# A change to a kernel

A Trainium2 kernel in raw Bass. Each change is traced through the code before it is run; then its result is given, and at the end why.

## The inputs

From the reference program:

~~~python
kernel_name = 'mk_adaln_d1_jaxref_r4_47b42b'
~~~

The reference program's inputs, by name, type and shape:

~~~text
L0_attn_input_: float32 [4, 512, 512]
L0_attn_in_proj_w: float32 [3136, 512]
L0_attn_conv1d_weight: float32 [2048, 1, 4]
L0_attn_conv1d_bias: float32 [2048]
L0_attn_z_bias: float32 [1024]
L0_attn_D: float32 [64]
L0_attn_out_proj_w: float32 [512, 1024]
L0_ffn_weight: float32 [512, 512]
L0_ffn_bias: float32 [512]
L0_c: float32 [4, 512]
L0_wmod: float32 [512, 3072]
~~~

## The kernel

This version passes the check below. Parts that the changes do not touch are left out, as marked.

~~~python
from contextlib import ExitStack
import concourse.bass as bass
from concourse import mybir
F32 = mybir.dt.float32
F32R = mybir.dt.float32r
ALU = mybir.AluOpType
ACT = mybir.ActivationFunctionType
P = 128
NB, L, D = 4, 512, 512
DI, NG, NS, NH = 1024, 8, 64, 64
HD = DI // NH
HG = NH // NG
KC = D // P
Q = 128
NC = L // Q
GP = NG // 2
NT = 6
KS = 4
BIG = 16384.0
DT_MAX = 87.0
EPS = 1e-5
R_MASK, R_NEG, R_POS, R_ALL = 0, 64, 80, 96
GROUPS = [[0, 1], [2, 3]] + [[m] for m in range(4, 18)]
FS = [1, 3, 6, 9, 12, 15]
W_SLOT = {n: n + 4 for n in range(10)}
PREP = 1
class Step:
    def __init__(self, gp, b):
        self.gp, self.b = gp, b
    def n(self, per_step, off):
        return self.gp * (4 * per_step) + (per_step * self.b + off)
    def next(self):
        return Step(self.gp, self.b + 1) if self.b < 3 else Step(self.gp + 1, 0)
    def prev(self):
        return Step(self.gp, self.b - 1) if self.b else Step(self.gp - 1, 3)
    @property
    def par(self):
        return self.b % 2
def wait(eng, sem, count):
    if not isinstance(count, int) or count > 0:
        eng.wait_ge(sem, count)
class Shared:
    pass
def adaln_kernel(nc, x, w_in, conv_w, conv_b, z_bias, d_skip, w_out, w_ffn, b_ffn, cond, w_mod, out):
    with ExitStack() as ctx:
        s = Shared()
        def sb(name, shape, dt=F32):
            return ctx.enter_context(nc.sbuf_tensor(name, shape, dt))
        s.bank = [ctx.enter_context(nc.psum_tensor(f"bank{i}", [P, 512], F32)) for i in range(8)]
# ... lines 50 to 52 left out
        s.y_d = nc.dram_tensor("y_scratch", (NG * P, NB * L), F32).ap()
        s.ea_d = nc.dram_tensor("ea_scratch", (NB * NH, L), F32).ap()
        s.dd_d = nc.dram_tensor("dd_scratch", (NB * NH, L), F32).ap()
        s.a_d = nc.dram_tensor("a_scratch", (2, NB * NH, L), F32).ap()
        s.na_d = nc.dram_tensor("na_scratch", (2, NB * NH, L), F32).ap()
        s.cd_d = nc.dram_tensor("cd_scratch", (NH, NB * NC), F32).ap()
        s.g_d = nc.dram_tensor("gate_scratch", (2, NB, D), F32).ap()
        with ExitStack() as main_ctx:
            def sbm(name, shape, dt=F32):
                return main_ctx.enter_context(nc.sbuf_tensor(name, shape, dt))
# ... lines 63 to 73 left out
def tile_rows(gp, t):
    if t < 2:
        return (2 * gp + t) * P
    if t < 4:
        return gp * P + (DI if t == 2 else DI + NG * NS)
    return (2 * gp + t - 4) * P + DI + 2 * NG * NS
def prologue(nc, s, x, w_in, conv_w, conv_b, z_bias, d_skip, cond, w_mod):
    with ExitStack() as ctx:
        def sb(name, shape, dt=F32):
            return ctx.enter_context(nc.sbuf_tensor("p_" + name, shape, dt))
        def sem(name):
            return ctx.enter_context(nc.semaphore("p_" + name))
# ... lines 86 to 89 left out
        st, mv, rstd = sb("st", [P, 2, 6]), sb("mv", [P, 2, 2]), sb("rstd", [P, 2, 2])
# ... lines 91 to 114 left out
        N_SMALL = 2 * 16 + GP + 2
        A_DD, A_SUM, A_PARTS, A_END, A_EA, A_ALL = 23, 25, 29, 30, 31, 31
        SEC = [1, 0, 4, 3, 2, 5]
        MOD_BANK = [6, 7, 0, 1]
# ... lines 119 to 218 left out
        def _(dve):
# ... lines 220 to 230 left out
            def modulation(n):
                dve.wait_ge(mod_pe, n + 1)
                dve.tensor_scalar(s.mod_t[:, n, :, :],
                                  s.bank[MOD_BANK[n]][:, 0:KC * NB].rearrange("p (k b) -> p k b", k=KC),
                                  1.0 - n % 2, None, ALU.add).then_inc(mod_ready, 1)
            def statistics(i):
                dve.wait_ge(d_x[i % 4], 16 * (i // 4 + 1))
                dve.bn_stats(st[:, i % 2, :], xt[:, i % 4, :]).then_inc(ln_bn, 1)
                dve.wait_ge(ln_bn, i + 1)
                if i >= 2:
                    dve.wait_ge(ln_rs, i - 1)
                    dve.wait_ge(ln_n, i - 1)
                dve.bn_aggr(mv[:, i % 2, :], st[:, i % 2, :]).then_inc(ln_st, 1)
            def normalize(i):
                dve.wait_ge(ln_rs, i + 1)
                if i >= 2:
                    dve.wait_ge(t_pe, i - 1)
                dve.tensor_scalar(xn[:, i % 2, :], xt[:, i % 4, :], mv[:, i % 2, 0:1], rstd[:, i % 2, 1:2],
                                  ALU.subtract, ALU.mult).then_inc(ln_n, 1)
            def split(b, k):
                n = b * KC + k
                dve.wait_ge(h_act, n + 1)
                dve.tensor_copy(s.h_hi[:, b, k, :], hf[:, n % 2, :]).then_inc(h_hi, 1)
                dve.wait_ge(h_hi, n + 1)
                dve.tensor_tensor(s.h_lo[:, b, k, :], hf[:, n % 2, :], s.h_hi[:, b, k, :].bitcast(F32),
                                  ALU.subtract).then_inc(h_lo, 1)
# ... lines 257 to 271 left out
            def link(ins):
                count[0] += 1
                ins.then_inc(a_v, 1)
                dve.wait_ge(a_v, count[0])
# ... lines 276 to 325 left out
            dve.wait_ge(gate_v, 2)
            dve.tensor_scalar(rsg[:, :, :], rsg[:, :, :], -1.0, None, ALU.add).then_inc(gate_v, 1)
            dve.tensor_scalar(rabs[:, 0, :], rabs[:, 0, :], 0.25, 0.5, ALU.max, ALU.mult).then_inc(gate_v, 1)
            dve.tensor_scalar(rabs[:, 1, :], rabs[:, 1, :], 0.25, None, ALU.max).then_inc(gate_v, 1)
            dve.wait_ge(gate_v, 5)
            for n in range(2):
                dve.tensor_tensor(rows[:, n, :], rsg[:, n, :], rabs[:, n, :], ALU.mult).then_inc(gate_ready, 1)
            for n in range(2 * NT):
                t, hh = n // 2, n % 2
                dve.wait_ge(w_act, n + 1)
                dve.tensor_tensor(s.w_lo[:, t, 2 * hh:2 * hh + 2, :],
                                  s.bank[hh][:, 0:2 * P].rearrange("p (k r) -> p k r", k=2),
                                  s.w_hi[:, t, 2 * hh:2 * hh + 2, :].bitcast(F32), ALU.subtract).then_inc(w_dve, 1)
        @block.scalar
        def _(act):
# ... lines 341 to 357 left out
            act.activation(wa_hi[:, :, 64:128], s.bank[5][:, 0:KC * NH].rearrange("p (k h) -> p k h", k=KC),
                           ACT.Copy).then_inc(wa_act, 1)
            act.wait_ge(mod_ready, 2)
            for n in range(NB * KC):
# ... lines 362 to 382 left out
            for n in range(2 * NT):
                t, hh = n // 2, n % 2
                act.wait_ge(wt_pe, n + 1)
                act.activation(s.w_hi[:, t, 2 * hh:2 * hh + 2, :],
                               s.bank[hh][:, 0:2 * P].rearrange("p (k r) -> p k r", k=2), ACT.Copy).then_inc(w_act, 1)
        @block.tensor
        def _(pe):
# ... lines 390 to 394 left out
            def section(n):
                pe.wait_ge(d_wm[n % 2], 16 * (n // 2 + 1))
                for m in range(KC):
                    for k in range(KC):
                        ins = pe.matmul(s.bank[MOD_BANK[n]][:, m * NB:(m + 1) * NB],
                                        wm[:, n % 2, k, m * P:(m + 1) * P], scT[:, k, :],
                                        start=(k == 0), stop=(k == KC - 1))
                ins.then_inc(mod_pe, 1)
# ... lines 403 to 452 left out
                    pe.wait_ge(w_dve, n - 1)
                for k in range(2):
                    ins = pe.transpose(s.bank[hh][:, k * P:(k + 1) * P],
                                       wraw[:, t % 2, (2 * hh + k) * P:(2 * hh + k + 1) * P], s.ident[:, :])
                ins.then_inc(wt_pe, 1)
def halves_before(b, k):
    if b < 2:
        return 0
    return max(0, min(10, k - 4)) if b == 2 else 10 + min(2, k)
def main_part(nc, s, w_in):
    with ExitStack() as ctx:
        def sb(name, shape, dt=F32):
            return ctx.enter_context(nc.sbuf_tensor("m_" + name, shape, dt))
        def sem(name):
            return ctx.enter_context(nc.semaphore("m_" + name))
        wraw = sb("wraw", [P, 2, D])
        gcs = sb("gcs", [P, 22])
        cd = sb("cd", [P, GP, HG, NB * NC])
        cv, th = sb("cv", [P, 2, L]), sb("th", [P, 2, L])
        xs, gate = sb("xs", [P, 2, 2, L]), sb("gate", [P, 2, 2, L])
        Bt = sb("Bt", [P, 2, L])
        Ct = sb("Ct", [P, 2, 2, L])
        ea, dd = sb("ea", [P, 2, 2, L]), sb("dd", [P, 2, 2, L])
        E, M = sb("E", [P, 4, 4 * Q]), sb("M", [P, 4, 4 * Q])
        Gm = sb("Gm", [P, 2, Q])
        Xp = sb("Xp", [P, 2, 2 * HG, 32])
        Xw = sb("Xw", [P, 2, HG * HD])
        BTs = sb("BTs", [P, P])
        S, S1 = sb("S", [P, HG * HD]), sb("S1", [P, HG * HD])
        ytmp, y1 = sb("ytmp", [P, 2, Q]), sb("y1", [P, 2, 2, L])
        t1 = sb("t1", [P, 2, L])
        A, DB, YB, GB, SB = s.bank[0:2], s.bank[2:4], s.bank[4:6], s.bank[6], s.bank[7]
        cd_ready, zeroed, gcs_ready = sem("cd_ready"), sem("zeroed"), sem("gcs_ready")
        rl_ready, eb_ready, wraw_ready = ([sem(f"{n}{i}") for i in range(2)] for n in ("rl_ready", "eb_ready", "wraw_ready"))
        in_done, lin_done, tap_done, conv_done, tanh_done, silu_done = (
            sem(n) for n in ("in_done", "lin_done", "tap_done", "conv_done", "tanh_done", "silu_done"))
        d_done, exp_done, prep_done, gm_done, m_done, yd_done = (
            sem(n) for n in ("d_done", "exp_done", "prep_done", "gm_done", "m_done", "yd_done"))
        bt_done, bt_read, xp_done, xw_done, st_done, s_part, s_new, yo_done = (
            sem(n) for n in ("bt_done", "bt_read", "xp_done", "xw_done", "st_done", "s_part", "s_new", "yo_done"))
        yo_scaled, y1_done, t1_done, t2_done, y_out, y_stored = (
            sem(n) for n in ("yo_scaled", "y1_done", "t1_done", "t2_done", "y_out", "y_stored"))
        w_pe, w_hi_done, w_lo_done = sem("w_pe"), sem("w_hi_done"), sem("w_lo_done")
        block = ctx.enter_context(nc.Block())
        def run(eng, step):
            for b in range(4):
                step(Step(0, b))
            with eng.Fori(1, GP - 1) as gp:
                for b in range(4):
                    step(Step(gp, b))
            for b in range(4):
                step(Step(GP - 1, b))
        def last(st):
            return isinstance(st.gp, int) and st.gp == GP - 1
        def ahead(st):
            return not (last(st) and st.b == 3)
        def nxt(st, c, by=1):
            return (st, c + by) if c + by < NC else (st.next(), c + by - NC)
        def tok(c):
            return slice(c * Q, (c + 1) * Q)
        @block.sync
        def _(sp):
# ... lines 515 to 520 left out
            def load_decays(st, c):
                for h in range(HG):
                    sp.dma_start(s.R[R_POS + h:R_ALL:HG, c % 2, :, h * Q:(h + 1) * Q].bitcast(F32),
                                 a_v[:, st.b, st.gp, :, h, tok(c)]).then_inc(rl_ready[c % 2], 16)
                for r in range(2):
                    sp.dma_start(s.Lm[R_NEG + r * HG:R_NEG + (r + 1) * HG, c % 2, :, :].bitcast(F32),
                                 na_v[r, st.b, st.gp, :, :, tok(c)].rearrange("q h t -> h q t"))\
                      .then_inc(rl_ready[c % 2], 16)
            def load_scales(st):
                for q in range(2):
                    for dst, src in ((ea, ea_v), (dd, dd_v)):
                        for_heads = src[st.b, st.gp, q].unsqueeze(1).broadcast_to([HG, HD, L])
                        sp.dma_start(dst[:, st.par, q, :], for_heads).then_inc(eb_ready[st.par], 16)
            def load_weights(gp, t):
                for_pair = w_rows(gp, t)
                sp.dma_start(wraw[:, t % 2, :], for_pair).then_inc(wraw_ready[t % 2], 16)
# ... lines 537 to 539 left out
            def w_rows(gp, t):
                return w_x[gp, t] if t < 2 else w_bc[t - 2, gp] if t < 4 else w_z[gp, t - 4]
            def step(st):
                for c in range(NC):
                    j4 = st.n(16, 4 * c)
                    st2, c2 = nxt(st, c, 2)
                    if ahead(st) or c < 2:
                        sp.wait_ge(d_done, j4 + 4)
                        load_decays(st2, c2)
                    if c == 1:
                        if not (isinstance(st.gp, int) and st.gp == 0 and st.b == 0):
                            store(st.prev())
                        if ahead(st):
                            load_scales(st.next())
                    if not last(st):
                        if st.b == 1 and c == 2:
                            wait(sp, w_pe, st.gp * 12)
                            load_weights(st.gp + 1, 0)
                            load_weights(st.gp + 1, 1)
                        if st.b == 2 and c in (1, 2):
                            for t in (2 * c, 2 * c + 1):
                                sp.wait_ge(w_pe, st.gp * 12 + (2 * t - 2))
                                load_weights(st.gp + 1, t)
            def store(st):
                sp.wait_ge(y_out, st.n(1, 1))
                sp.dma_start(y_v[st.gp][:, :, st.b * L:(st.b + 1) * L], t1[:, :, :]).then_inc(y_stored, 16)
            for q in range(2):
                sp.dma_start(cd[64 * q:64 * q + 64, :, :, :],
                             cd_v[q].unsqueeze(0).broadcast_to([NS, GP, HG, NB * NC])).then_inc(cd_ready, 16)
# ... lines 569 to 575 left out
        def _(pe):
            def project(st, m):
                t, part = m // 3, m % 3
                if part == 0:
                    if st.b == 0 and not (isinstance(st.gp, int) and st.gp == 0):
                        pe.wait_ge(w_lo_done, st.gp * 12 + (2 * t + 2 - 12))
                    if t < 2:
                        wait(pe, lin_done, st.n(6, t - 1))
                    else:
                        pe.wait_ge(conv_done, st.n(4, t - 1))
                for n in range(4 * part, 4 * part + 4):
                    k, w, h = n // 3, (s.w_hi, s.w_hi, s.w_lo)[n % 3], (s.h_hi, s.h_lo, s.h_hi)[n % 3]
                    ins = pe.matmul(A[t % 2][:, :], w[:, t, k, :], h[:, st.b, k, :], start=(n == 0), stop=(n == 11))
                if part == 2:
                    ins.then_inc(in_done, 1)
            def decays(st, c, sl):
                q, hh = sl // 2, sl % 2
                if sl == 0:
                    pe.wait_ge(rl_ready[c % 2], st.n(2 * 160, (c // 2 + 1) * 160))
                wait(pe, exp_done, st.n(16, 4 * c + sl - 1))
                pe.matmul(DB[sl % 2][:, :], s.Lm[:, c % 2, q, :], s.R[:, c % 2, q, hh * 512:(hh + 1) * 512],
                          start=True, stop=True).then_inc(d_done, 1)
            def prepare(st, c):
                if c == 0:
                    pe.wait_ge(silu_done, st.n(6, 4))
                wait(pe, gm_done, st.n(4, c))
                for q in range(2):
                    pe.transpose(GB[:, q * P:(q + 1) * P], xs[:, st.par, q, tok(c)], s.ident[:, :])
                pe.matmul(GB[:, 256:512], Bt[:, st.par, tok(c)], Ct[:, st.par, :, tok(c)],
                          start=True, stop=True).then_inc(prep_done, 1)
                if c < 3:
                    wait(pe, s_new, st.n(3, c))
                    pe.transpose(SB[:, 0:P], Bt[:, st.par, tok(c)], s.ident[:, :]).then_inc(bt_done, 1)
            def weights(gp, n):
                t, hh = n // 2, n % 2
                if hh == 0:
                    pe.wait_ge(wraw_ready[t % 2], gp * 48 + 16 * (t // 2 + 1))
                for k in range(2):
                    ins = pe.transpose(SB[:, 256 + k * P:256 + (k + 1) * P],
                                       wraw[:, t % 2, (2 * hh + k) * P:(2 * hh + k + 1) * P], s.ident[:, :])
                ins.then_inc(w_pe, 1)
            def step(st):
                nx = st.next()
                for k in range(16):
                    c, sl = k // 4, k % 4
                    stn, cn = nxt(st, c)
                    if sl == 0 and c < 3:
                        pe.wait_ge(xw_done, st.n(3, c + 1))
                        pe.wait_ge(bt_read, st.n(3, c + 1))
                        if halves_before(st.b, k) and not last(st):
                            pe.wait_ge(w_lo_done, st.gp * 12 + halves_before(st.b, k))
                        for q in range(2):
                            ins = pe.matmul(SB[64 * q:64 * q + 64, P:2 * P], BTs[:, 64 * q:64 * q + 64], Xw[:, q, :],
                                            start=True, stop=True)
                        ins.then_inc(st_done, 1)
                    if sl == 0:
                        wait(pe, y1_done, st.n(4, c - 1))
                    if sl == 0 and c > 0:
                        pe.wait_ge(s_new, st.n(3, c))
                        pe.matmul(YB[c % 2][:, 256:512], S[:, :], Ct[:, st.par, :, tok(c)],
                                  start=True, stop=True).then_inc(yo_done, 1)
                    if ahead(st) or c < 3:
                        decays(stn, cn, sl)
                    pe.wait_ge(m_done, st.n(16, 4 * c + sl + 1))
                    if sl == 0:
                        pe.wait_ge(xp_done, st.n(4, c + 1))
                    q = sl // 2
                    for hh in range(4):
                        h = 4 * (sl % 2) + hh
                        j = h // 2
                        ins = pe.matmul(YB[c % 2][32 * j:32 * j + 32, q * Q:(q + 1) * Q], Xp[:, c % 2, q * HG + h, :],
                                        M[:, sl, hh * Q:(hh + 1) * Q], start=(h % 2 == 0), stop=(h % 2 == 1))
                    ins.then_inc(yd_done, 1)
                    if ahead(st):
                        for m in GROUPS[k]:
                            project(nx, m)
                    if sl == PREP and (ahead(st) or c < 3):
                        if halves_before(st.b, k) and not last(st):
                            pe.wait_ge(w_lo_done, st.gp * 12 + halves_before(st.b, k))
                        prepare(stn, cn)
                    n = halves_before(st.b, k)
                    if halves_before(st.b, k + 1) > n and not last(st):
                        pe.wait_ge(bt_read, st.n(3, bt_count(c, sl)))
                        wait(pe, s_new, st.n(3, min(c + 1, 3)))
                        wait(pe, w_lo_done, st.gp * 12 + n)
                        weights(st.gp, n)
            def bt_count(c, sl):
                own = min(c + 1, 3) if sl < PREP else min(c + 2, 3)
                return 4 if c == 3 and sl >= PREP else own
            for m in range(18):
                project(Step(0, 0), m)
# ... lines 667 to 671 left out
        def _(act):
            def linear(st, t):
                act.wait_ge(in_done, st.n(6, t + 1))
                wait(act, silu_done, st.n(6, t - 1))
                act.wait_ge(gcs_ready, st.gp + 1)
                o = t * (KS + 1)
                scale, bias = (gcs[:, o + KS - 1:o + KS], gcs[:, o + KS:o + KS + 1]) if t < 4 else (1.0, gcs[:, 16 + t:17 + t])
                act.activation(cv[:, t % 2, :], A[t % 2][:, :], ACT.Identity, scale=scale, bias=bias).then_inc(lin_done, 1)
            def tanh(st, t):
                if t < 4:
                    act.wait_ge(conv_done, st.n(4, t + 1))
                else:
                    act.wait_ge(lin_done, st.n(6, t + 1))
                act.activation(th[:, t % 2, :], cv[:, t % 2, :], ACT.Tanh, scale=0.5).then_inc(tanh_done, 1)
            def exponent(st, c, sl):
                act.wait_ge(d_done, st.n(16, 4 * c + sl + 1))
                wait(act, m_done, st.n(16, 4 * c + sl - 3))
                act.activation(E[:, sl, :], DB[sl % 2][:, :], ACT.Exp).then_inc(exp_done, 1)
            def spread(st, c):
                act.wait_ge(prep_done, st.n(4, c + 1))
                wait(act, yd_done, st.n(16, 4 * (c - 1)))
                wait(act, xw_done, st.n(3, c - 1) if c else st.n(3, 0))
                out = Xp[:, c % 2, :, :].rearrange("p (j e) (m d) -> p j (e m) d", e=2, d=HD)[:, :, 0:4:3, :]
                act.activation(out, GB[:, 0:256].rearrange("p (j e d) -> p j e d", e=2, d=HD), ACT.Copy)\
                   .then_inc(xp_done, 1)
                if c < 3:
                    act.wait_ge(bt_done, st.n(3, c + 1))
                    wait(act, st_done, st.n(3, c))
                    act.activation(BTs[:, :], SB[:, 0:P], ACT.Copy).then_inc(bt_read, 1)
            def step(st):
                nx = st.next()
                for k in range(16):
                    c, sl = k // 4, k % 4
                    stn, cn = nxt(st, c)
                    if ahead(st) or c < 3:
                        exponent(stn, cn, sl)
                    for t in range(NT):
                        if FS[t] + 1 == k and ahead(st):
                            tanh(nx, t)
                        if FS[t] + 1 == k + 16 and not first(st):
                            tanh(st, t)
                    for t in range(NT):
                        if FS[t] == k and ahead(st):
                            linear(nx, t)
                    if sl == PREP and (ahead(st) or c < 3):
                        spread(stn, cn)
                    n = halves_before(st.b, k)
                    if halves_before(st.b, k + 1) > n and not last(st):
                        act.wait_ge(w_pe, st.gp * 12 + n + 1)
                        act.activation(s.w_hi[:, n // 2, 2 * (n % 2):2 * (n % 2) + 2, :],
                                       SB[:, 256:512].rearrange("p (k r) -> p k r", k=2), ACT.Copy).then_inc(w_hi_done, 1)
            def first(st):
                return isinstance(st.gp, int) and st.gp == 0 and st.b == 0
            for t in range(NT):
                linear(Step(0, 0), t)
                tanh(Step(0, 0), t)
            act.wait_ge(zeroed, 1)
            for sl in range(4):
# ... lines 730 to 733 left out
        def _(dve):
            def convolve(st, t):
                dve.wait_ge(lin_done, st.n(6, t + 1))
                for k in range(KS - 2, -1, -1):
                    lag, o = KS - 1 - k, t * (KS + 1) + k
                    if lag > 1:
                        dve.wait_ge(tap_done, st.n(8, 2 * t + lag - 1))
                    ins = dve.scalar_tensor_tensor(out=cv[:, t % 2, lag:], in0=A[t % 2][:, 0:L - lag],
                                                   scalar=gcs[:, o:o + 1], in1=cv[:, t % 2, lag:],
                                                   op0=ALU.mult, op1=ALU.add)
                    ins.then_inc(conv_done if k == 0 else tap_done, 1)
            def silu(st, t):
                dve.wait_ge(tanh_done, st.n(6, t + 1))
# ... lines 747 to 757 left out
                dve.scalar_tensor_tensor(out=dst, in0=th[:, t % 2, :], scalar=1.0, in1=cv[:, t % 2, :],
                                         op0=ALU.add, op1=ALU.mult).then_inc(silu_done, 1)
            def causal(st, c):
                dve.wait_ge(xp_done, st.n(4, c + 1))
                wait(dve, m_done, st.n(16, 4 * c))
                dve.tensor_tensor(Gm[:, :, :], GB[:, 256:512].rearrange("p (q s) -> p q s", q=2),
                                  s.tri[:, :].unsqueeze(1).broadcast_to([P, 2, Q]), ALU.mult).then_inc(gm_done, 1)
            def mix(st, c, sl):
                dve.wait_ge(exp_done, st.n(16, 4 * c + sl + 1))
                dve.wait_ge(gm_done, st.n(4, c + 1))
                wait(dve, yd_done, st.n(16, 4 * c + sl - 3))
                dve.tensor_tensor(M[:, sl, :].rearrange("p (h s) -> p h s", h=4),
                                  E[:, sl, :].rearrange("p (h s) -> p h s", h=4),
                                  Gm[:, sl // 2, :].unsqueeze(1).broadcast_to([P, 4, Q]), ALU.mult).then_inc(m_done, 1)
            def collect(st, c):
                dve.wait_ge(yd_done, st.n(16, 4 * c + 4))
                own = YB[c % 2][:, 0:256].rearrange("p (q s) -> p q s", q=2)
                if c == 0:
                    wait(dve, y_out, st.n(1, -1))
                    dve.tensor_copy(y1[:, st.par, :, tok(c)], own).then_inc(y1_done, 1)
                    return
                dve.wait_ge(yo_done, st.n(3, c))
                dve.wait_ge(eb_ready[st.par], st_eb(st))
                wait(dve, y1_done, st.n(4, c))
                dve.tensor_tensor(ytmp[:, :, :], YB[c % 2][:, 256:512].rearrange("p (q s) -> p q s", q=2),
                                  ea[:, st.par, :, tok(c)], ALU.mult).then_inc(yo_scaled, 1)
                dve.wait_ge(yo_scaled, st.n(3, c))
                dve.tensor_tensor(y1[:, st.par, :, tok(c)], own, ytmp[:, :, :], ALU.add).then_inc(y1_done, 1)
            def update(st, c):
                dve.wait_ge(st_done, st.n(3, c + 1))
                if c == 0:
                    wait(dve, yo_done, st.n(3, 0))
                    dve.tensor_copy(S[:, :], SB[:, P:2 * P]).then_inc(s_new, 1)
                    return
                dve.wait_ge(s_new, st.n(3, c))
                dve.tensor_tensor(S1[:, :].rearrange("p (h d) -> p h d", h=HG), S[:, :].rearrange("p (h d) -> p h d", h=HG),
                                  cd[:, st.gp, :, st.b * NC + c].unsqueeze(2).broadcast_to([P, HG, HD]),
                                  ALU.mult).then_inc(s_part, 1)
                dve.wait_ge(s_part, st.n(2, c))
                dve.wait_ge(yo_done, st.n(3, c))
                dve.tensor_tensor(S[:, :], S1[:, :], SB[:, P:2 * P], ALU.add).then_inc(s_new, 1)
            def step(st):
                nx = st.next()
                for k in range(16):
                    c, sl = k // 4, k % 4
                    stn, cn = nxt(st, c)
                    more = ahead(st) or c < 3
                    if sl == 0 and not (first(st) and c == 0):
                        collect(st, c - 1) if c else collect(st.prev(), 3)
                    if sl == 0 and c < 3:
                        update(st, c)
                    if sl == PREP + 1 and more:
                        causal(stn, cn)
                        mix(stn, cn, 0)
                        mix(stn, cn, 1)
                    if sl == PREP + 2 and more:
                        mix(stn, cn, 2)
                        mix(stn, cn, 3)
                    for t in range(NT):
                        if FS[t] + 2 == k and ahead(st):
                            silu(nx, t)
                        if FS[t] + 2 == k + 16 and not first(st):
                            silu(st, t)
                    for t in range(4):
                        if FS[t] == k and ahead(st):
                            convolve(nx, t)
                    n = halves_before(st.b, k)
                    if halves_before(st.b, k + 1) > n and not last(st):
                        w = slice(2 * (n % 2), 2 * (n % 2) + 2)
                        dve.wait_ge(w_hi_done, st.gp * 12 + n + 1)
                        dve.tensor_tensor(s.w_lo[:, n // 2, w, :], SB[:, 256:512].rearrange("p (k r) -> p k r", k=2),
                                          s.w_hi[:, n // 2, w, :].bitcast(F32), ALU.subtract).then_inc(w_lo_done, 1)
            def first(st):
                return isinstance(st.gp, int) and st.gp == 0 and st.b == 0
            def st_eb(st):
                return st.gp * 128 + 64 * (st.b // 2 + 1)
            dve.memset(Ct[:, :, :, :], 0.0)
            dve.memset(Xp[:, :, :, :], 0.0).then_inc(zeroed, 1)
# ... lines 836 to 848 left out
        def _(pool):
            def constants(gp):
                pool.tensor_copy(gcs[:, :], s.gpc[:, gp, :]).then_inc(gcs_ready, 1)
            def weigh(st, c):
                pool.wait_ge(xp_done, st.n(4, c + 1))
                wait(pool, st_done, st.n(3, c))
                src = Xp[:, c % 2, :, :].rearrange("p (j e) (m d) -> p j (e m) d", e=2, d=HD)[:, :, 0:4:3, :]
                w = s.wend[:, st.gp, st.b, c, :].rearrange("p (j e) -> p j e", e=2).unsqueeze(3).broadcast_to([P, HG, 2, HD])
                pool.tensor_tensor(Xw[:, :, :].rearrange("p q (j e d) -> p (q j) e d", e=2, d=HD), src, w,
                                   ALU.mult).then_inc(xw_done, 1)
            def skip(st):
                pool.wait_ge(silu_done, st.n(6, 2))
                pool.wait_ge(eb_ready[st.par], st.gp * 128 + 64 * (st.b // 2 + 1))
                wait(pool, y_stored, st.n(16, 0))
                pool.tensor_tensor(t1[:, :, :], xs[:, st.par, :, :], dd[:, st.par, :, :], ALU.mult).then_inc(t1_done, 1)
            def finish(st):
                pool.wait_ge(y1_done, st.n(4, 4))
                pool.wait_ge(t1_done, st.n(1, 1))
                pool.tensor_tensor(t1[:, :, :], t1[:, :, :], y1[:, st.par, :, :], ALU.add).then_inc(t2_done, 1)
                pool.wait_ge(t2_done, st.n(1, 1))
                pool.wait_ge(silu_done, st.n(6, 6))
                pool.tensor_tensor(t1[:, :, :], t1[:, :, :], gate[:, st.par, :, :], ALU.mult).then_inc(y_out, 1)
            def step(st):
                for c in range(NC):
                    if c == 0:
                        if st.b == 3 and not last(st):
                            pool.wait_ge(lin_done, st.n(6, 6))
                            pool.wait_ge(conv_done, st.n(4, 4))
                            constants(st.gp + 1)
                        if not (isinstance(st.gp, int) and st.gp == 0 and st.b == 0):
                            finish(st.prev())
                    if c == 1:
                        skip(st)
                    stn, cn = nxt(st, c)
                    if cn < 3 and (ahead(st) or c < 3):
                        weigh(stn, cn)
            constants(0)
            weigh(Step(0, 0), 0)
            run(pool, step)
            finish(Step(GP - 1, 3))
def tail_part(nc, s, x, w_out, w_ffn, b_ffn, out):
    with ExitStack() as ctx:
        def sb(name, shape, dt=F32):
            return ctx.enter_context(nc.sbuf_tensor("t_" + name, shape, dt))
        def sem(name):
            return ctx.enter_context(nc.semaphore("t_" + name))
        KI, TT = DI // P, L // P
# ... lines 896 to 909 left out
        st_, mv, rstd = sb("st", [P, 2, 6]), sb("mv", [P, 2, 2]), sb("rstd", [P, 2, 2])
# ... lines 911 to 913 left out
        OB, TB, FB, WB = s.bank[0:2], s.bank[2:4], s.bank[4:6], s.bank[6:8]
# ... lines 915 to 917 left out
        w_pe, w_act, w_dve, sg_half = sem("w_pe"), sem("w_act"), sem("w_dve"), sem("sg_half")
        al_pe, al_done, g_done = sem("al_pe"), sem("al_done"), sem("g_done")
        yhi_done, ylo_done, op_done = sem("yhi_done"), sem("ylo_done"), sem("op_done")
        gated, x2_done, bn_done, st_done, eps_done, rs_done, xn_done = (
            sem(n) for n in ("gated", "x2_done", "bn_done", "st_done", "eps_done", "rs_done", "xn_done"))
# ... lines 923 to 925 left out
        NW = 8 + 4
        def run(eng, step):
            for t in range(TT):
                step(Step(0, t))
            with eng.Fori(1, NB - 1) as b:
                for t in range(TT):
                    step(Step(b, t))
            for t in range(TT):
                step(Step(NB - 1, t))
        def is_last(st):
            return isinstance(st.gp, int) and st.gp == NB - 1 and st.b == TT - 1
        def two_more(st):
            return not (isinstance(st.gp, int) and st.gp == NB - 1 and st.b >= TT - 2)
        def two_back(st):
            return not (isinstance(st.gp, int) and st.gp == 0 and st.b < 2)
        def is_first(st):
            return isinstance(st.gp, int) and st.gp == 0 and st.b == 0
        @block.sync
        def _(sp):
# ... lines 945 to 947 left out
            def load(st):
                sp.dma_start(yt[:, st.b, :, :], y_v[st.gp, st.b]).then_inc(d_y[st.b], 16)
                sp.dma_start(xt[:, st.b, :], x_v[st.gp, st.b]).then_inc(d_x[st.b], 16)
            def store(st):
                sp.wait_ge(o_done, st.n(1, 1))
                sp.dma_start(o_v[st.gp, st.b], o[:, st.b % 2, :]).then_inc(d_out[st.b % 2], 16)
            def step(st):
                if not (isinstance(st.gp, int) and st.gp == NB - 1):
                    sp.wait_ge(ylo_done, st.n(1, 1))
                    sp.wait_ge(x2_done, st.n(1, 1))
                    load(Step(st.gp + 1, st.b))
                if not is_first(st):
                    store(st.prev())
# ... lines 961 to 963 left out
            for r in range(2, 4):
                sp.wait_ge(w_pe, 2 * r - 2)
                sp.dma_start(wo_raw[:, r % 2, :], w_out[r * P:(r + 1) * P, :]).then_inc(d_wo[r % 2], 16)
            load(Step(0, 1))
            for r in range(4):
                if r >= 2:
                    sp.wait_ge(w_pe, 8 + r - 1)
                sp.dma_start(wf_raw[:, r % 2, :], w_ffn[r * P:(r + 1) * P, :]).then_inc(d_wf[r % 2], 16)
            for t in range(2, TT):
# ... lines 973 to 978 left out
        def _(act):
# ... lines 980 to 982 left out
            act.dma_start(bias[:, :], b_ffn.rearrange("(o n) -> o n", o=1).broadcast_to([P, D])).then_inc(d_g, 16)
            def split(st):
                act.wait_ge(d_y[st.b], st.gp * 16 + 16)
                wait(act, op_done, st.n(1, -1))
                act.activation(y_hi[:, st.b % 2, :, :], yt[:, st.b, :, :], ACT.Copy).then_inc(yhi_done, 1)
            def step(st):
                act.wait_ge(ylo_done, st.n(1, 1))
                if two_more(st):
                    split(st.next().next())
                act.wait_ge(w_act, NW)
                act.wait_ge(tr_done, st.n(1, 1))
                wait(act, hlo_done, st.n(1, -1))
                for k in range(KC):
                    ins = act.activation(hf[:, st.b % 2, k, :], TB[st.b % 2][:, k * P:(k + 1) * P], ACT.Identity,
                                         scale=s.mod_t[:, 2, k, st.gp].unsqueeze(1), bias=s.mod_t[:, 3, k, st.gp].unsqueeze(1))
                ins.then_inc(hf_done, 1)
            for n in range(8):
                r, hh = n // 2, n % 2
                act.wait_ge(w_pe, n + 1)
                act.activation(wo_hi[:, 4 * hh:4 * hh + 4, r * P:(r + 1) * P],
                               WB[hh][:, :].rearrange("p (k e) -> p k e", k=4), ACT.Copy).then_inc(w_act, 1)
            split(Step(0, 0))
            split(Step(0, 1))
            for r in range(4):
                act.wait_ge(w_pe, 8 + r + 1)
                act.activation(absw[:, :, r * P:(r + 1) * P], WB[r % 2][:, :].rearrange("p (k e) -> p k e", k=4),
                               ACT.Abs).then_inc(w_act, 1)
            run(act, step)
        @block.gpsimd
        def _(pool):
            pool.memset(ones[:, :], 1.0).then_inc(konst, 1)
            pool.memset(half[:, :], -0.5).then_inc(konst, 1)
            pool.memset(eps[:, :], EPS).then_inc(konst, 1)
            def split(st):
                pool.wait_ge(yhi_done, st.n(1, 1))
                pool.tensor_tensor(y_lo[:, st.b % 2, :, :], yt[:, st.b, :, :], y_hi[:, st.b % 2, :, :].bitcast(F32),
                                   ALU.subtract).then_inc(ylo_done, 1)
            def step(st):
                pool.wait_ge(st_done, st.n(1, 1))
                pool.tensor_tensor(rstd[:, st.b % 2, 0:1], mv[:, st.b % 2, 1:2], eps[:, :], ALU.add).then_inc(eps_done, 1)
                pool.wait_ge(eps_done, st.n(1, 1))
                pool.tensor_tensor(rstd[:, st.b % 2, 1:2], rstd[:, st.b % 2, 0:1], half[:, :], ALU.pow).then_inc(rs_done, 1)
                if two_more(st):
                    split(st.next().next())
                pool.wait_ge(g_done, 2)
                pool.wait_ge(x2_done, st.n(1, 1))
                wait(pool, o_done, st.n(1, -1))
                pool.tensor_tensor(f1[:, st.b % 2, :], x2[:, st.b, :], gbias[:, st.gp, :], ALU.add).then_inc(res_done, 1)
            pool.wait_ge(konst, 3)
            split(Step(0, 0))
# ... lines 1033 to 1042 left out
        def _(dve):
            def residual(st):
# ... lines 1045 to 1049 left out
                wait(dve, res_done, st.n(1, -3))
                dve.tensor_tensor(x2[:, st.b, :], att[:, st.b % 2, :], xt[:, st.b, :], ALU.add).then_inc(x2_done, 1)
                dve.wait_ge(x2_done, st.n(1, 1))
                dve.bn_stats(st_[:, st.b % 2, :], x2[:, st.b, :]).then_inc(bn_done, 1)
# ... lines 1054 to 1057 left out
            def normalize(st):
                dve.wait_ge(rs_done, st.n(1, 1))
                wait(dve, tr_done, st.n(1, -1))
                dve.tensor_scalar(xn[:, st.b % 2, :], x2[:, st.b, :], mv[:, st.b % 2, 0:1], rstd[:, st.b % 2, 1:2],
                                  ALU.subtract, ALU.mult).then_inc(xn_done, 1)
            def split(st):
                dve.wait_ge(hf_done, st.n(1, 1))
                wait(dve, ffn_done, st.n(1, -1))
                dve.tensor_copy(h_hi[:, st.b % 2, :, :], hf[:, st.b % 2, :, :]).then_inc(hhi_done, 1)
                dve.wait_ge(hhi_done, st.n(1, 1))
                dve.tensor_tensor(h_lo[:, st.b % 2, :, :], hf[:, st.b % 2, :, :], h_hi[:, st.b % 2, :, :].bitcast(F32),
                                  ALU.subtract).then_inc(hlo_done, 1)
            def finish(st):
                dve.wait_ge(ffn_done, st.n(1, 1))
                if st.b >= 2:
                    dve.wait_ge(d_out[st.b % 2], st.gp * 32 + 16)
                elif not (isinstance(st.gp, int) and st.gp == 0):
                    dve.wait_ge(d_out[st.b % 2], st.gp * 32)
                dve.tensor_tensor(o[:, st.b % 2, :], FB[st.b % 2][:, :], gsc[:, st.gp, :], ALU.mult).then_inc(f1_done, 1)
                dve.wait_ge(f1_done, st.n(1, 1))
                dve.wait_ge(res_done, st.n(1, 1))
                dve.tensor_tensor(o[:, st.b % 2, :], o[:, st.b % 2, :], f1[:, st.b % 2, :], ALU.add).then_inc(o_done, 1)
            def step(st):
                residual(st)
                if two_back(st):
                    finish(st.prev().prev())
                normalize(st)
                if not is_first(st):
                    split(st.prev())
# ... lines 1087 to 1109 left out
            def project(st):
                pe.wait_ge(ylo_done, st.n(1, 1))
                wait(pe, gated, st.n(1, -1))
                i = st.b % 2
                for k in range(KI):
                    for n, (y, w) in enumerate(((y_hi, wo_hi), (y_lo, wo_hi), (y_hi, wo_lo))):
                        ins = pe.matmul(OB[i][:, :], y[:, i, k, :], w[:, k, :], start=(k == 0 and n == 0),
                                        stop=(k == KI - 1 and n == 2))
                ins.then_inc(op_done, 1)
            def turn(st):
                i = st.b % 2
                pe.wait_ge(xn_done, st.n(1, 1))
                wait(pe, hf_done, st.n(1, -1))
                for k in range(KC):
                    ins = pe.transpose(TB[i][:, k * P:(k + 1) * P], xn[:, i, k * P:(k + 1) * P], s.ident[:, :])
                ins.then_inc(tr_done, 1)
            def linear(st):
                i = st.b % 2
                pe.wait_ge(hlo_done, st.n(1, 1))
                wait(pe, f1_done, st.n(1, -1))
                for k in range(KC):
                    for n, h in enumerate((h_hi, h_lo)):
                        ins = pe.matmul(FB[i][:, :], h[:, i, k, :], sign[:, k, :], start=(k == 0 and n == 0),
                                        stop=(k == KC - 1 and n == 1))
                ins.then_inc(ffn_done, 1)
            def step(st):
                if not is_last(st):
                    project(st.next())
                turn(st)
                if not is_first(st):
                    linear(st.prev())
# ... lines 1141 to 1162 left out
_INS = ['L0_attn_input_', 'L0_attn_in_proj_w', 'L0_attn_conv1d_weight', 'L0_attn_conv1d_bias', 'L0_attn_z_bias',
        'L0_attn_D', 'L0_attn_out_proj_w', 'L0_ffn_weight', 'L0_ffn_bias', 'L0_c', 'L0_wmod']
_OUTS = [((NB, L, D), 'float32')]
def kernel(**inputs):
# ... lines 1167 to 1172 left out
    for name in _INS:
        a = _np.ascontiguousarray(inputs[name])
        arrays[f"in_{name}_dram"] = a
        args[name] = nc.dram_tensor(f"in_{name}_dram", a.shape, _mybir.dt.from_np(a.dtype), kind="ExternalInput").ap()
    for i, (shape, dtype) in enumerate(_OUTS):
        dt = _mybir.dt.from_np(_np.dtype(dtype))
        out = nc.dram_tensor(f"out_{i}_dram", shape, dt, kind="ExternalOutput").ap()
# ... lines 1180 to 1186 left out
~~~

## The check

Each version is built for the chip and then run in the instruction-level simulator with its race detector on. The run must end, and the outputs must be finite and agree with the reference within bounds. A version can fail by a data race, a semaphore race, a deadlock, NaN or inf, wrong values, a read of memory that it has not written, or a refusal by the build. The simulator fills memory that was never written with NaN and refuses most reads of bytes that still belong to an earlier tile.

## Change 1, to the kernel above

~~~diff
--- before.py
+++ after.py
@@ -22,7 +22,7 @@
 R_MASK, R_NEG, R_POS, R_ALL = 0, 64, 80, 96
 GROUPS = [[0, 1], [2, 3]] + [[m] for m in range(4, 18)]
 FS = [1, 3, 6, 9, 12, 15]
-W_SLOT = {n: n + 4 for n in range(10)}
+W_SLOT = [6, 7, 10, 11, 14, 15, 18, 19, 22, 23, 26, 27]
 PREP = 1
 class Step:
     def __init__(self, gp, b):
@@ -456,9 +456,7 @@
                                        wraw[:, t % 2, (2 * hh + k) * P:(2 * hh + k + 1) * P], s.ident[:, :])
                 ins.then_inc(wt_pe, 1)
 def halves_before(b, k):
-    if b < 2:
-        return 0
-    return max(0, min(10, k - 4)) if b == 2 else 10 + min(2, k)
+    return sum(slot < 16 * (b - 2) + k for slot in W_SLOT)
 def main_part(nc, s, w_in):
     with ExitStack() as ctx:
         def sb(name, shape, dt=F32):
@@ -466,6 +464,7 @@
         def sem(name):
             return ctx.enter_context(nc.semaphore("m_" + name))
         wraw = sb("wraw", [P, 2, D])
+        wst = sb("wst", [P, 2, 2 * P])
         gcs = sb("gcs", [P, 22])
         cd = sb("cd", [P, GP, HG, NB * NC])
         cv, th = sb("cv", [P, 2, L]), sb("th", [P, 2, L])
@@ -479,7 +478,7 @@
         Xw = sb("Xw", [P, 2, HG * HD])
         BTs = sb("BTs", [P, P])
         S, S1 = sb("S", [P, HG * HD]), sb("S1", [P, HG * HD])
-        ytmp, y1 = sb("ytmp", [P, 2, Q]), sb("y1", [P, 2, 2, L])
+        y1 = sb("y1", [P, 2, 2, L])
         t1 = sb("t1", [P, 2, L])
         A, DB, YB, GB, SB = s.bank[0:2], s.bank[2:4], s.bank[4:6], s.bank[6], s.bank[7]
         cd_ready, zeroed, gcs_ready = sem("cd_ready"), sem("zeroed"), sem("gcs_ready")
@@ -492,7 +491,7 @@
             sem(n) for n in ("bt_done", "bt_read", "xp_done", "xw_done", "st_done", "s_part", "s_new", "yo_done"))
         yo_scaled, y1_done, t1_done, t2_done, y_out, y_stored = (
             sem(n) for n in ("yo_scaled", "y1_done", "t1_done", "t2_done", "y_out", "y_stored"))
-        w_pe, w_hi_done, w_lo_done = sem("w_pe"), sem("w_hi_done"), sem("w_lo_done")
+        w_pe, w_copied, w_hi_done, w_lo_done = sem("w_pe"), sem("w_copied"), sem("w_hi_done"), sem("w_lo_done")
         block = ctx.enter_context(nc.Block())
         def run(eng, step):
             for b in range(4):
@@ -556,10 +555,10 @@
                             wait(sp, w_pe, st.gp * 12)
                             load_weights(st.gp + 1, 0)
                             load_weights(st.gp + 1, 1)
-                        if st.b == 2 and c in (1, 2):
-                            for t in (2 * c, 2 * c + 1):
-                                sp.wait_ge(w_pe, st.gp * 12 + (2 * t - 2))
-                                load_weights(st.gp + 1, t)
+                        if (st.b, c) in ((2, 2), (2, 3), (3, 0), (3, 1)):
+                            t = 4 * (st.b - 2) + c
+                            sp.wait_ge(w_pe, st.gp * 12 + (2 * t - 2))
+                            load_weights(st.gp + 1, t)
             def store(st):
                 sp.wait_ge(y_out, st.n(1, 1))
                 sp.dma_start(y_v[st.gp][:, :, st.b * L:(st.b + 1) * L], t1[:, :, :]).then_inc(y_stored, 16)
@@ -619,15 +618,6 @@
                 for k in range(16):
                     c, sl = k // 4, k % 4
                     stn, cn = nxt(st, c)
-                    if sl == 0 and c < 3:
-                        pe.wait_ge(xw_done, st.n(3, c + 1))
-                        pe.wait_ge(bt_read, st.n(3, c + 1))
-                        if halves_before(st.b, k) and not last(st):
-                            pe.wait_ge(w_lo_done, st.gp * 12 + halves_before(st.b, k))
-                        for q in range(2):
-                            ins = pe.matmul(SB[64 * q:64 * q + 64, P:2 * P], BTs[:, 64 * q:64 * q + 64], Xw[:, q, :],
-                                            start=True, stop=True)
-                        ins.then_inc(st_done, 1)
                     if sl == 0:
                         wait(pe, y1_done, st.n(4, c - 1))
                     if sl == 0 and c > 0:
@@ -649,15 +639,24 @@
                     if ahead(st):
                         for m in GROUPS[k]:
                             project(nx, m)
+                    if sl == 0 and c < 3:
+                        pe.wait_ge(xw_done, st.n(3, c + 1))
+                        pe.wait_ge(bt_read, st.n(3, c + 1))
+                        if halves_before(st.b, k) and not last(st):
+                            pe.wait_ge(w_copied, st.gp * 12 + halves_before(st.b, k))
+                        for q in range(2):
+                            ins = pe.matmul(SB[64 * q:64 * q + 64, P:2 * P], BTs[:, 64 * q:64 * q + 64], Xw[:, q, :],
+                                            start=True, stop=True)
+                        ins.then_inc(st_done, 1)
                     if sl == PREP and (ahead(st) or c < 3):
                         if halves_before(st.b, k) and not last(st):
-                            pe.wait_ge(w_lo_done, st.gp * 12 + halves_before(st.b, k))
+                            pe.wait_ge(w_copied, st.gp * 12 + halves_before(st.b, k))
                         prepare(stn, cn)
                     n = halves_before(st.b, k)
                     if halves_before(st.b, k + 1) > n and not last(st):
                         pe.wait_ge(bt_read, st.n(3, bt_count(c, sl)))
                         wait(pe, s_new, st.n(3, min(c + 1, 3)))
-                        wait(pe, w_lo_done, st.gp * 12 + n)
+                        wait(pe, w_copied, st.gp * 12 + n)
                         weights(st.gp, n)
             def bt_count(c, sl):
                 own = min(c + 1, 3) if sl < PREP else min(c + 2, 3)
@@ -718,8 +717,10 @@
                     n = halves_before(st.b, k)
                     if halves_before(st.b, k + 1) > n and not last(st):
                         act.wait_ge(w_pe, st.gp * 12 + n + 1)
+                        wait(act, w_lo_done, st.gp * 12 + n - 1)
                         act.activation(s.w_hi[:, n // 2, 2 * (n % 2):2 * (n % 2) + 2, :],
                                        SB[:, 256:512].rearrange("p (k r) -> p k r", k=2), ACT.Copy).then_inc(w_hi_done, 1)
+                        act.activation(wst[:, n % 2, :], SB[:, 256:512], ACT.Copy).then_inc(w_copied, 1)
             def first(st):
                 return isinstance(st.gp, int) and st.gp == 0 and st.b == 0
             for t in range(NT):
@@ -778,11 +779,10 @@
                     return
                 dve.wait_ge(yo_done, st.n(3, c))
                 dve.wait_ge(eb_ready[st.par], st_eb(st))
-                wait(dve, y1_done, st.n(4, c))
-                dve.tensor_tensor(ytmp[:, :, :], YB[c % 2][:, 256:512].rearrange("p (q s) -> p q s", q=2),
+                dve.tensor_tensor(y1[:, st.par, :, tok(c)], YB[c % 2][:, 256:512].rearrange("p (q s) -> p q s", q=2),
                                   ea[:, st.par, :, tok(c)], ALU.mult).then_inc(yo_scaled, 1)
                 dve.wait_ge(yo_scaled, st.n(3, c))
-                dve.tensor_tensor(y1[:, st.par, :, tok(c)], own, ytmp[:, :, :], ALU.add).then_inc(y1_done, 1)
+                dve.tensor_tensor(y1[:, st.par, :, tok(c)], own, y1[:, st.par, :, tok(c)], ALU.add).then_inc(y1_done, 1)
             def update(st, c):
                 dve.wait_ge(st_done, st.n(3, c + 1))
                 if c == 0:
@@ -821,12 +821,6 @@
                     for t in range(4):
                         if FS[t] == k and ahead(st):
                             convolve(nx, t)
-                    n = halves_before(st.b, k)
-                    if halves_before(st.b, k + 1) > n and not last(st):
-                        w = slice(2 * (n % 2), 2 * (n % 2) + 2)
-                        dve.wait_ge(w_hi_done, st.gp * 12 + n + 1)
-                        dve.tensor_tensor(s.w_lo[:, n // 2, w, :], SB[:, 256:512].rearrange("p (k r) -> p k r", k=2),
-                                          s.w_hi[:, n // 2, w, :].bitcast(F32), ALU.subtract).then_inc(w_lo_done, 1)
             def first(st):
                 return isinstance(st.gp, int) and st.gp == 0 and st.b == 0
             def st_eb(st):
@@ -868,6 +862,12 @@
                 pool.wait_ge(t2_done, st.n(1, 1))
                 pool.wait_ge(silu_done, st.n(6, 6))
                 pool.tensor_tensor(t1[:, :, :], t1[:, :, :], gate[:, st.par, :, :], ALU.mult).then_inc(y_out, 1)
+            def split(gp, n):
+                w = slice(2 * (n % 2), 2 * (n % 2) + 2)
+                src = wst[:, n % 2, :].rearrange("p (k r) -> p k r", k=2)
+                pool.wait_ge(w_copied, gp * 12 + n + 1)
+                pool.tensor_tensor(s.w_lo[:, n // 2, w, :], src, s.w_hi[:, n // 2, w, :].bitcast(F32),
+                                   ALU.subtract).then_inc(w_lo_done, 1)
             def step(st):
                 for c in range(NC):
                     if c == 0:
@@ -877,11 +877,14 @@
                             constants(st.gp + 1)
                         if not (isinstance(st.gp, int) and st.gp == 0 and st.b == 0):
                             finish(st.prev())
-                    if c == 1:
-                        skip(st)
                     stn, cn = nxt(st, c)
                     if cn < 3 and (ahead(st) or c < 3):
                         weigh(stn, cn)
+                    if c == 2:
+                        skip(st)
+                    if not last(st):
+                        for n in range(halves_before(st.b, 4 * c), halves_before(st.b, 4 * c + 4)):
+                            split(st.gp, n)
             constants(0)
             weigh(Step(0, 0), 0)
             run(pool, step)
~~~

### Trace

1. Hunks in order.
 - `W_SLOT` becomes twelve slots, and `halves_before` counts the slots below `16 * (b - 2) + k`.
 - New SBUF `wst` [P, 2, 256]; `ytmp` is dropped.
 - New semaphore `w_copied`.
 - SP loads weight tiles t=2..5 at (b,c) = (2,2), (2,3), (3,0), (3,1).
 - PE's state matmul (bank SB) moves behind `project`; three PE waits go from `w_lo_done` to `w_copied`.
 - ACT waits on `w_lo_done`, then adds a second copy of SB into `wst`.
 - `collect` scales into `y1` in place and loses a `y1_done` wait.
 - DVE loses the weight split; Pool gains `split`, and `skip` moves to c=2 after `weigh`.

2. Slots. b=0 gives `slot < -32 + k` and b=1 gives `slot < -16 + k`, so both count none. At b=2, halves 0..5 fall at k=6,7,10,11,14,15; at b=3, halves 6..11 fall at k=2,3,6,7,10,11. That is twelve per gp, matching every `gp * 12` base. All have sl 2 or 3, so `bt_count` gives min(c+2,3), or 4 at c=3. k=15 needs `bt_read` n(3,4), which ACT increments in `spread` at k=13. The counts agree.

3. Is w_hi overwritten while PE still reads it? During b=2 PE projects b=3 with the old weights: t=0 ends at k=1, t=1 at k=3, t=2 at k=6, t=3 at k=9, t=4 at k=12, t=5 at k=15. The first replacing halves are transposed at b2 k=6, 10, 14 and b3 k=2, 6, 10, each later on PE. ACT's `act.wait_ge(w_pe, st.gp * 12 + n + 1)` follows an increment issued after those matmuls; the Trainium skill's TensorE page says matmuls complete in program order. Pool writes w_lo only after `w_copied`, hence also after them.

4. Is each new tile ready in time? For the next gp at b=0, `project` waits `w_lo_done` gp*12+2t+2 in old-gp terms. t=2 starts at b3 k=4 and needs 6; t=3 at k=7 needs 8; t=4 at k=10 needs 10; t=5 at k=13 needs 12. Their halves are issued by k=15 of b2, then k=3, 7 and 11 of b3. Pool splits 4,5 at b2 c=3, 6,7 at b3 c=0, 8,9 at c=1 and 10,11 at c=2. Whether Pool can reach them is step 8.

5. Reuse of `wst`. ACT writes `wst[:, n % 2, :]` after `wait(act, w_lo_done, st.gp * 12 + n - 1)`. Half n-2 is complete at exactly that count. For n=0 at gp=1 the count is 11, which covers half 10 of gp 0, the last user of slot 0. At gp=0, n=0 and 1 give -1 and 0, which `wait` skips. The slot is free in all cases.

6. Does `w_copied` cover the w_hi write, now that nothing waits on `w_hi_done`? The w_hi copy precedes the wst copy on ACT, and the PSUM page describes the ScalarE queue as strict FIFO, with increments on instruction completion. The kernel relies on that form elsewhere: tail ACT increments `hf_done` only on the last of four activations. Both writes target SBUF from one bank by the same pipe, so the Pool read is covered. All Pool operands are SBUF; the F32R output after an F32 subtraction has the form of the tail's `y_lo`. wst holds the same SB values DVE used to read.

7. Bank SB (7). Can two engines meet there? `weights` waits `bt_read`, `s_new` n(3,min(c+1,3)) and `w_copied` n, so the BT copy, DVE's `update` read and the prior half's two copies are over. Next PE writes: at k=8 the state matmul waits for halves 0,1; at k=13 `prepare` waits for 0..3; at b3 k=0 for 0..5; at b3 k=4 for 0..7; at b3 k=8 for 0..9; k=13 for all 12. DVE's next SB read follows `st_done`, itself behind the `w_copied` wait. No two engines overlap.

8. Deadlock from the moved state matmul or from Pool? PE at sl=0 of chunk c needs `y1_done` n(4,c-1), `s_new` n(3,c), `m_done` for mix(c,0), and `xp_done`; DVE and ACT made these in the previous chunk. At k=4, `project` m=6 needs conv_done n(4,1), from `convolve` at k=1, before DVE stops in `update` at k=4. k=8 takes m=10, part 1, no wait. k=0 needs only linear results from earlier. So `st_done` arrives, DVE continues, and `spread` at k=1 gets its st_done.
 Pool b2 c=3: `weigh` (b3,0) needs xp_done from k=13, then splits follow ACT k=14,15. b3 c=0: `constants`, `finish(b2)` on DVE's k=0 `collect`, `weigh` (b3,1) on st_done from PE k=0, splits 6,7. c=1: xp from k=5 and st_done from k=4, splits 8,9 before PE's k=10 demand. c=2: `skip`, whose y_stored comes from SP at c=1 after `finish(b2)`, then splits 10,11 for k=13. ACT half 8 at k=6 needs split 6, available. No cycle.

9. SP. t=2 at (2,2) waits w_pe 2, half 1 at k=7; it is needed at k=14. t=3 at (2,3) waits 4 (k=11), needed at b3 k=2. t=4 at (3,0) waits 6 (b2 k=15), needed at b3 k=6. t=5 at (3,1) waits 8 (b3 k=3), needed at k=10. Each waited half is the last reader of the same `t % 2` buffer. Decay loads stand ahead of these waits, and the following chunk's load is needed later than the waited half. `wraw_ready` totals stay 48 per parity per gp.

10. `y1` in place. The earlier reader of this parity is `finish` two steps back, closed by `wait(dve, y_out, st.n(1, -1))` in c=0, ahead of c≥1 on DVE. Scaled value and add are separated by `yo_scaled` n(3,c). The dropped `y1_done` wait guarded ytmp's reuse; token slices of y1 differ per c. `finish` still waits all four `y1_done`. The add reads one PSUM and one SBUF tensor.

11. State order. PE now issues yo before the state matmul; `update` still waits `yo_done` n(3,c) and st_done before writing S. `Xw` and `BTs` rewrites still wait `st_done`.

12. Later `skip`: can `silu` for st+2 overwrite `xs[st.par]` at st+1 k=3? The guard inside `silu` is left out. Printed lines order it regardless: Pool runs `skip` at c=2, then `weigh` (st+1,0) at c=3; PE's state matmul at st+1 k=0 waits its xw_done, and DVE's `update` waits that st_done before k=3. dd's refill still follows `y_out`. t1's reuse keeps `y_stored`.

13. Space grows by 2048 - 1024 bytes per partition; the full total cannot be formed from the printed lines.

14. Weighing: no fault was found. The riskiest access is Pool's read of `wst` and w_hi, closed by `pool.wait_ge(w_copied, gp * 12 + n + 1)` with ACT's FIFO order, and on reuse by ACT's `w_lo_done` wait. The forecast is a pass, with residual doubt over space and the omitted lines.

Verdict before the run: it passes the check (chance of passing: 87 in 100).

### Result

The version passed the check.

## Why change 1 passed

A near version deadlocked:

~~~text
DeadlockException: Deadlock detected!
simulate(): machine quiescent with 5 timeline(s) still parked — deadlock:
  Core 0: PE waits for SP, SP waits for PE.
  The program has branches, so an instruction said to be still to come may never run.
  Core 0: PE is stuck at I-3290 (EventSemaphore, just before kernel.py:595): m_rl_ready1 (Sem148) is 960 and must be >= 1120. SP I-1283 (DMACopy, kernel.py:522) would add 16, but comes 1 instruction after I-1281, where SP is stuck; 179 more instructions would add to it.
[cut]
~~~

From that version to this one:

~~~diff
--- before.py
+++ after.py
@@ -556,8 +556,8 @@
                             load_weights(st.gp + 1, 0)
                             load_weights(st.gp + 1, 1)
-                        if st.b == 2 and c in (1, 2):
-                            for t in (2 * c, 2 * c + 1):
-                                sp.wait_ge(w_pe, st.gp * 12 + (2 * t - 2))
-                                load_weights(st.gp + 1, t)
+                        if (st.b, c) in ((2, 2), (2, 3), (3, 0), (3, 1)):
+                            t = 4 * (st.b - 2) + c
+                            sp.wait_ge(w_pe, st.gp * 12 + (2 * t - 2))
+                            load_weights(st.gp + 1, t)
             def store(st):
                 sp.wait_ge(y_out, st.n(1, 1))
@@ -719,4 +719,6 @@
                         act.wait_ge(w_pe, st.gp * 12 + n + 1)
                         wait(act, w_lo_done, st.gp * 12 + n - 1)
+                        act.activation(s.w_hi[:, n // 2, 2 * (n % 2):2 * (n % 2) + 2, :],
+                                       SB[:, 256:512].rearrange("p (k r) -> p k r", k=2), ACT.Copy).then_inc(w_hi_done, 1)
                         act.activation(wst[:, n % 2, :], SB[:, 256:512], ACT.Copy).then_inc(w_copied, 1)
             def first(st):
@@ -865,7 +867,4 @@
                 src = wst[:, n % 2, :].rearrange("p (k r) -> p k r", k=2)
                 pool.wait_ge(w_copied, gp * 12 + n + 1)
-                pool.wait_ge(in_done, Step(gp, 3).n(6, n // 2 + 1))
-                pool.tensor_copy(s.w_hi[:, n // 2, w, :], src).then_inc(w_hi_done, 1)
-                pool.wait_ge(w_hi_done, gp * 12 + n + 1)
                 pool.tensor_tensor(s.w_lo[:, n // 2, w, :], src, s.w_hi[:, n // 2, w, :].bitcast(F32),
                                    ALU.subtract).then_inc(w_lo_done, 1)
~~~

The easiest place to break is SP's single in-order stream, where a weight load waits on `w_pe` ahead of decay loads that PE needs.

In the near version, b=2, c=2 loads t=4 and t=5. The t=5 wait is `st.gp * 12 + 8`, met only when PE transposes half 7, at slot 19, which is b=3, k=3. SP's decays for (b=3, c=1) come after it, at c=3, and PE needs them at b=3, k=0. The message fits: at gp=0, `st.n(2 * 160, (c // 2 + 1) * 160)` for b=3, c=1 is 960 + 160 = 1120, while 960 is six times 160, the loads of the odd chunks of b=0 to 2. The visible message does not print SP's wait, but the code leaves only `w_pe` 8: with PE at b=3, k=0, halves 0 to 5 have met the wait for 6, and the `d_done` wait at b=2, c=3 needs 48, which PE's decays for (b=2, c=3) reach at k=11.

Here there is one tile per chunk: `if (st.b, c) in ((2, 2), (2, 3), (3, 0), (3, 1)):`. Waits 2, 4, 6, 8 are met at b=2 k=7, 11, 15 and b=3 k=3. The decays queued behind each are needed at b=3 k=0, 4, 8 and 12, always later.

The rule comes from the code and the message: a wait on SP must not need PE progress that itself needs a later SP load. The other differing hunks do not explain this cycle.

On a chip. No chip run of this version is shown, and a pass in the simulator leaves that open.

The trace in hindsight. The forecast was right. Step 9 decided it: its four `w_pe` waits are correct, and "the following chunk's load is needed later than the waited half" is the near version's fault in reverse, though stated without figures. They are k=7, 11, 15, 3 against b=3 k=0, 4, 8, 12.

Step 8 has a false clause: "k=0 needs only linear results from earlier". At b=3 the next step has b=0, so m=0 also waits `w_lo_done` at gp*12+2; Pool's splits 0 and 1 at b=2, c=1 supply it.

The other counts hold. The result settles the space doubt of steps 13 and 14 for the build, and that the omitted lines do not break this run.

To carry over. When loads gated on a consumer's progress are moved or rescheduled on one in-order DMA-issuing queue, compare each wait's meeting point with the first need of every load queued behind it, across the step boundary.
